# Score mask moved from a PSUM-seeding matmul to an fp32 tensor added on VectorE, with the second matrix's demodulation scheduled one step earlier

A Trainium2 kernel in raw Bass, reviewed for correctness before it was run.

## The reference

~~~python
import numpy as np
import jax
import jax.numpy as jnp
def _softmax(x, axis=-1):
    return jax.nn.softmax(x, axis=axis)
def _gelu(x):
    return jax.nn.gelu(x, approximate=True)
def _silu(x):
    return jax.nn.silu(x)
def _sigmoid(x):
    return jax.nn.sigmoid(x)
def _layernorm(x, axis=-1, eps=1e-05):
    m = jnp.mean(x, axis=axis, keepdims=True)
    v = jnp.var(x, axis=axis, keepdims=True)
    return (x - m) / jnp.sqrt(v + eps)
def _scatter_add(tgt, idx, src, axis=0):
    return tgt.at[idx].add(src)
def _segment_sum(src, seg, n):
    return jax.ops.segment_sum(src, seg, n)
kernel_name = 'mk_cond_resid_d2_seqx_r2_f69f0a'
def setup_inputs(seed: int=0):
    np.random.seed(seed)
    _w = jnp.asarray
    def _rec_inputs():
        import jax
        import jax.numpy as jnp
        _rk = jax.random.key(seed)
        x = 7.22e-05 + 1 * jax.random.normal(jax.random.fold_in(_rk, 1), (128, 128, 512), jnp.float32)
        _lenS = 128 - jax.random.randint(jax.random.fold_in(_rk, 7), (128,), 0, max(1, 128 // 4) + 1, jnp.int32)
        _lenS2 = 128 - jax.random.randint(jax.random.fold_in(_rk, 8), (128,), 0, max(1, 128 // 4) + 1, jnp.int32)
        cond_512 = 0.0061147 + 1.02565 * jax.random.normal(jax.random.fold_in(_rk, 11), (128, 256), jnp.float32)
        return (x, cond_512)
    x, cond_512 = _rec_inputs()
    def _L0_cond_setup():
        import jax, jax.numpy as jnp
        import numpy as np
        import math
        HEAD_NUM = 16
        EPS = 1e-08
        def modulated_linear(x, s, aff_w, aff_b, w, b):
            style = s @ aff_w.T + aff_b
            w_mod = w[None, :, :] * style[:, None, :]
            demod = jax.lax.rsqrt(jnp.sum(w_mod * w_mod, axis=2) + EPS)
            w_mod = w_mod * demod[:, :, None]
            return jnp.einsum('bni,boi->bno', x, w_mod) + b
        key = jax.random.key(seed)
        ks = jax.random.split(key, 6)
        B, N, F, S = (8, 512, 512, 256)
        return {'x': jax.random.normal(ks[0], (B, N, F), dtype=jnp.float32), 's': jax.random.normal(ks[1], (B, S), dtype=jnp.float32), 'k_aff_w': jax.random.normal(ks[2], (F, S), dtype=jnp.float32) * 0.02, 'k_aff_b': jnp.ones((F,), dtype=jnp.float32), 'k_w': jax.random.normal(ks[3], (F, F), dtype=jnp.float32) * 0.02, 'k_b': jnp.zeros((F,), dtype=jnp.float32), 'o_aff_w': jax.random.normal(ks[4], (F, S), dtype=jnp.float32) * 0.02, 'o_aff_b': jnp.ones((F,), dtype=jnp.float32), 'o_w': jax.random.normal(ks[5], (F, F), dtype=jnp.float32) * 0.02, 'o_b': jnp.zeros((F,), dtype=jnp.float32)}
    _L0_cond_all = _L0_cond_setup()
    _L0_cond_in = {k: v for k, v in _L0_cond_all.items() if k in ('k_aff_w', 'k_aff_b', 'k_w', 'k_b', 'o_aff_w', 'o_aff_b', 'o_w', 'o_b')}
    del _L0_cond_all
    def _L1_cond_setup():
        import jax, jax.numpy as jnp
        import numpy as np
        W_DIM = 256
        CLAMP = 256.0
        key = jax.random.key(seed)
        ks = jax.random.split(key, 6)
        B, L, C = (8, 4096, 512)
        return {'x': jax.random.normal(ks[0], (B, L, C), dtype=jnp.float32), 'w': jax.random.normal(ks[1], (B, W_DIM), dtype=jnp.float32), 'weight': jax.random.normal(ks[2], (C, C), dtype=jnp.float32), 'bias': jax.random.normal(ks[3], (C,), dtype=jnp.float32), 'affine_w': jax.random.normal(ks[4], (C, W_DIM), dtype=jnp.float32), 'affine_b': jnp.ones((C,), dtype=jnp.float32)}
    _L1_cond_all = _L1_cond_setup()
    _L1_cond_in = {k: v for k, v in _L1_cond_all.items() if k in ('weight', 'bias', 'affine_w', 'affine_b')}
    del _L1_cond_all
    return {'x': x, 'cond_512': cond_512, 'L0_cond_k_aff_w': _L0_cond_in['k_aff_w'], 'L0_cond_k_aff_b': _L0_cond_in['k_aff_b'], 'L0_cond_k_w': _L0_cond_in['k_w'], 'L0_cond_k_b': _L0_cond_in['k_b'], 'L0_cond_o_aff_w': _L0_cond_in['o_aff_w'], 'L0_cond_o_aff_b': _L0_cond_in['o_aff_b'], 'L0_cond_o_w': _L0_cond_in['o_w'], 'L0_cond_o_b': _L0_cond_in['o_b'], 'L1_cond_weight': _L1_cond_in['weight'], 'L1_cond_bias': _L1_cond_in['bias'], 'L1_cond_affine_w': _L1_cond_in['affine_w'], 'L1_cond_affine_b': _L1_cond_in['affine_b']}
def reference(x, cond_512, L0_cond_k_aff_w, L0_cond_k_aff_b, L0_cond_k_w, L0_cond_k_b, L0_cond_o_aff_w, L0_cond_o_aff_b, L0_cond_o_w, L0_cond_o_b, L1_cond_weight, L1_cond_bias, L1_cond_affine_w, L1_cond_affine_b):
    import jax
    import jax.numpy as jnp
    def _L0_cond_ref(x, s, k_aff_w, k_aff_b, k_w, k_b, o_aff_w, o_aff_b, o_w, o_b):
        import jax, jax.numpy as jnp
        import numpy as np
        import math
        HEAD_NUM = 16
        EPS = 1e-08
        def modulated_linear(x, s, aff_w, aff_b, w, b):
            style = s @ aff_w.T + aff_b
            w_mod = w[None, :, :] * style[:, None, :]
            demod = jax.lax.rsqrt(jnp.sum(w_mod * w_mod, axis=2) + EPS)
            w_mod = w_mod * demod[:, :, None]
            return jnp.einsum('bni,boi->bno', x, w_mod) + b
        B, N, F = x.shape
        H = HEAD_NUM
        D = F // H
        kx = modulated_linear(x, s, k_aff_w, k_aff_b, k_w, k_b)
        kx = kx.reshape(B, N, H, D)
        q = k = v = kx
        scores = jnp.einsum('bnhd,bnjd->bnhj', q, k) / math.sqrt(D)
        A = jax.nn.softmax(scores, axis=-1)
        out = jnp.einsum('bnhj,bnjd->bnhd', A, v).reshape(B, N, F)
        out = modulated_linear(out, s, o_aff_w, o_aff_b, o_w, o_b)
        return out
    def _L1_cond_ref(x, w, weight, bias, affine_w, affine_b):
        import jax, jax.numpy as jnp
        import numpy as np
        W_DIM = 256
        CLAMP = 256.0
        B, L, C = x.shape
        gain = 1.0 / np.sqrt(W_DIM).astype(np.float32)
        styles = w @ (affine_w * gain).T + affine_b
        ws = weight[None, :, :] * styles[:, None, :]
        dcoefs = jax.lax.rsqrt(jnp.sum(ws * ws, axis=2) + 1e-08)
        xm = x * styles[:, None, :]
        y = jnp.einsum('blc,oc->blo', xm, weight)
        y = y * dcoefs[:, None, :]
        y = jnp.clip(y + bias, -CLAMP, CLAMP)
        return y
    x = x + _L0_cond_ref(x, cond_512, L0_cond_k_aff_w, L0_cond_k_aff_b, L0_cond_k_w, L0_cond_k_b, L0_cond_o_aff_w, L0_cond_o_aff_b, L0_cond_o_w, L0_cond_o_b)
    x = x + _L1_cond_ref(x, cond_512, L1_cond_weight, L1_cond_bias, L1_cond_affine_w, L1_cond_affine_b)
    return x
_drawn_inputs = setup_inputs
def setup_inputs(seed=0):
    import zlib
    import numpy as np
    out = dict(_drawn_inputs(seed))
    spreads = {'L0_cond_k_aff_b': (1.0, 0.2),
     'L0_cond_k_b': (0.0, 0.1),
     'L0_cond_o_aff_b': (1.0, 0.2),
     'L0_cond_o_b': (0.0, 0.1),
     'L1_cond_affine_b': (1.0, 0.2)}
    factors = {}
    for name, (base, spread) in spreads.items():
        noise = np.random.default_rng([zlib.crc32(name.encode()), seed]).standard_normal(out[name].shape)
        drawn = base * np.exp(spread * noise) if base else spread * noise
        out[name] = jnp.asarray(drawn.astype(out[name].dtype))
    for name, factor in factors.items():
        out[name] = (out[name] * factor).astype(out[name].dtype)
    return out
~~~

## The kernel before

This version passed the check below.

Parts that the change does not touch are left out, as marked.

~~~python
from contextlib import ExitStack
import concourse.bass as bass
from concourse import mybir
F32 = mybir.dt.float32
F32R = mybir.dt.float32r
BF16 = mybir.dt.bfloat16
ALU = mybir.AluOpType
ACT = mybir.ActivationFunctionType
AX_X = mybir.AxisListType.X
P = 128
HD = 32
EPS = 1e-8
CLAMP = 256.0
MASKED = -1e30
K_STYLE, O_STYLE, L_STYLE, K_DEMOD, O_DEMOD, L_DEMOD = range(6)
K_MAT, O_MAT, L_MAT = range(3)
BANK_K = (1, 2, 0, 1)
BANK_O = (2, 0, 1, 2)
BANK_L = (2, 0, 1, 0)
BANK_KN = (3, 3, 5, 3)
BANK_ITEMS = (4, 5, 3, 5)
BANK_ATTN = (4, 4, 4, 4)
BANK_OUT = (3, 4, 5, 3)
BANK_X = (5, 3, 4, 0)
BANK_AFF = (0, 1)
BANK_STYLE = 2
BANK_W = (0, 1, 2, 0)
BANK_NORM = 1
def modulated_chain_kernel(nc, x, cond, k_aff_w, k_aff_b, k_w, k_b, o_aff_w, o_aff_b, o_w, o_b,
                           l_w, l_b, l_aff_w, l_aff_b, out):
    B, N, F = x.shape
    S = cond.shape[1]
    C = F // P
    GB = 512 // N
    G = B // GB
    SC = S // P
    H = F // HD
    STRIPS = P // HD
    QUADS = P // HD
    PAIR = HD // H
    Q = HD // PAIR // QUADS
    SCALE = 1.0 / float(HD) ** 0.5
    GAIN = 1.0 / float(S) ** 0.5
    assert N == P and B == P and C == 4 and GB == 4 and Q == 4 and G % 2 == 0
    assert HD == 32 and PAIR * H == HD
    with ExitStack() as ctx:
        def sb(name, shape, dt=F32):
            return ctx.enter_context(nc.sbuf_tensor(name, shape, dt))
        def sem(name):
            return ctx.enter_context(nc.semaphore(name))
        w_high = [sb(f"w_high{m}", [P, C, F], F32R) for m in range(3)]
        w_low = [sb(f"w_low{m}", [P, C, F], F32R) for m in range(3)]
        mods = sb("mods", [P, 6, C, B])
        bias = sb("bias", [P, 6, C])
        ident = sb("ident", [P, P])
        same_lhs = sb("same_lhs", [P, QUADS, PAIR, H], BF16)
        same_rhs = sb("same_rhs", [P, Q * STRIPS, PAIR, H], BF16)
        x_in = sb("x_in", [P, GB, F])
        x_res = [sb(f"x_res{p}", [P, C, GB, N]) for p in range(2)]
        xm = sb("xm", [P, 2, GB * N])
        xm_high = sb("xm_high", [P, C, GB * N], F32R)
        xm_low = sb("xm_low", [P, C, GB * N], F32R)
        keys = sb("keys", [P, C, GB, N])
        keys_strip = sb("keys_strip", [P, GB, 32, H])
        keys_spread = sb("keys_spread", [P, STRIPS, HD * H])
        keys_item = sb("keys_item", [P, Q, P])
        row_max = sb("row_max", [P, Q * STRIPS])
        row_sum = sb("row_sum", [P, Q * STRIPS])
        row_inv = sb("row_inv", [P, Q * STRIPS])
        soft = sb("soft", [P, Q * STRIPS, HD])
        probs = sb("probs", [P, Q * STRIPS, HD])
        probs_spread = sb("probs_spread", [P, QUADS, Q * STRIPS * HD])
        attn_nat = sb("attn_nat", [P, H, HD])
        attn = sb("attn", [P, C, N])
        attn_high = sb("attn_high", [P, C, GB, N], F32R)
# ... lines 76 to 82 left out
        ps_scores = ctx.enter_context(nc.psum_tensor("ps_scores", [P, Q * STRIPS, HD], F32))
        ps_attn = ctx.enter_context(nc.psum_tensor("ps_attn", [P, Q, P], F32))
        ps_gen = [ctx.enter_context(nc.psum_tensor(f"ps_gen{i}", [P, 512], F32)) for i in range(6)]
        small_loaded = sem("small_loaded")
        aff_loaded = [sem(f"aff_loaded{m}") for m in range(3)]
        w_loaded = [sem(f"w_loaded{m}") for m in range(3)]
        const_step = sem("const_step")
        small_turned = sem("small_turned")
        small_kept = sem("small_kept")
# ... lines 92 to 101 left out
        norm_kept = sem("norm_kept")
        norm_step = sem("norm_step")
        root_made = sem("root_made")
        mods_ready = sem("mods_ready")
        x_loaded = sem("x_loaded")
        x_turned = sem("x_turned")
        xm_made = sem("xm_made")
        x_res_made = sem("x_res_made")
        xm_high_made = sem("xm_high_made")
        xm_low_made = sem("xm_low_made")
        keys_summed = sem("keys_summed")
        keys_made = sem("keys_made")
        keys_turned = sem("keys_turned")
        keys_strip_made = sem("keys_strip_made")
        items_turned = sem("items_turned")
        keys_spread_made = sem("keys_spread_made")
        keys_item_made = sem("keys_item_made")
        scores_ready = sem("scores_ready")
        max_made = sem("max_made")
        shifted = sem("shifted")
        exp_made = sem("exp_made")
        sum_made = sem("sum_made")
        sum_inverted = sem("sum_inverted")
        soft_made = sem("soft_made")
        probs_made = sem("probs_made")
        probs_spread_made = sem("probs_spread_made")
        attn_summed = sem("attn_summed")
        attn_nat_made = sem("attn_nat_made")
        attn_turned = sem("attn_turned")
        attn_styled = sem("attn_styled")
        attn_high_made = sem("attn_high_made")
        attn_low_made = sem("attn_low_made")
        o_summed = sem("o_summed")
        x1_made = sem("x1_made")
        x1m_made = sem("x1m_made")
        x1m_high_made = sem("x1m_high_made")
        x1m_low_made = sem("x1m_low_made")
# ... lines 139 to 146 left out
        def over_n(ap, groups):
            return ap.unsqueeze(2).to_broadcast([P, groups, N])
        def batches(t):
            return bass.ds(GB * t, GB) if not isinstance(t, int) else slice(GB * t, GB * t + GB)
        def starts(t):
            return isinstance(t, int) and t == 0
        def column(n):
            return bass.ds(n, 1) if not isinstance(n, int) else slice(n, n + 1)
        def wait(eng, semaphore, value):
            if not isinstance(value, int) or value > 0:
                eng.wait_ge(semaphore, value)
        def whole_run(iteration):
            iteration(0, 0)
# ... lines 160 to 165 left out
        def parts(t):
            if not isinstance(t, int):
                return True, True, True, True
            return t < G, t + 1 < G, 1 <= t <= G, 2 <= t <= G + 1
        def flat(tile):
            dims = " ".join("abc"[:len(tile.shape) - 1])
            return tile[:] if len(tile.shape) == 2 else tile[:].rearrange(f"p {dims} -> p ({dims})")
# ... lines 173 to 185 left out
        def _(sp):
# ... lines 187 to 190 left out
            def load_matrix(m):
                aff, w = ((k_aff_w, k_w), (o_aff_w, o_w), (l_aff_w, l_w))[m]
                wait(sp, aff_turned, SC * m if m == L_MAT else 0)
                sp.dma_start(aff_nat[m], aff.rearrange("(c p) s -> p c s", p=P)).then_inc(aff_loaded[m], 16)
                wait(sp, w_turned, C * m if m == L_MAT else 0)
                sp.dma_start(w_nat[m], w.rearrange("(c p) f -> p c f", p=P)).then_inc(w_loaded[m], 16)
            load_matrix(K_MAT)
            def load_x(t):
                wait(sp, x_turned, C * t)
                sp.dma_start(x_in[:], x[batches(t)].rearrange("b n f -> n b f")).then_inc(x_loaded, 16)
            def store_out(t):
                sp.wait_ge(x_out_made, GB * t + GB)
                sp.dma_start(out[batches(t)].rearrange("b n f -> n b f"), x_out[:]).then_inc(out_stored, 16)
            def spread_keys(t, b):
                n = GB * t + b
                sp.wait_ge(keys_strip_made, n + 1)
                if b != 1:
                    wait(sp, scores_ready, n)
                for s in range(STRIPS):
                    strip = slice(HD * s, HD * s + HD)
                    sp.dma_start(keys_spread[strip, s, :], keys_strip[strip, b].rearrange("p n h -> p (n h)"))\
                      .then_inc(keys_spread_made, 16)
            def spread_probs(t, b):
                n = GB * t + b
                sp.wait_ge(probs_made, n + 1)
                wait(sp, attn_summed, n)
                for s in range(QUADS):
                    quad = slice(HD * s, HD * s + HD)
                    sp.dma_start(probs_spread[quad, s, :], probs[quad].rearrange("p k h -> p (k h)"))\
                      .then_inc(probs_spread_made, 16)
            load_x(0)
            load_matrix(O_MAT)
            sp.wait_ge(spread_zeroed, 1)
            spread_keys(0, 0)
            def iteration(t, p):
                attends, first, _, way_out = parts(t)
                if first and isinstance(t, int) and t == 0:
                    load_x(1)
                for b in range(GB):
# ... lines 230 to 236 left out
                        load_matrix(L_MAT)
                    if b == 1 and way_out:
                        store_out(t - 2)
                    if b == 2 and (not isinstance(t, int) or t + 2 < G):
                        load_x(t + 2)
                    if first and b == GB - 1:
                        spread_keys(t + 1, 0)
            loop = whole_run(iteration)
            loop(sp)
            for t in range(G - 2, G + 2):
                iteration(t, t % 2)
            sp.wait_ge(out_stored, 16 * G)
        @block.gpsimd
        def _(pool):
            nc.gpsimd.memset(ident[:], 0.0).then_inc(const_step, 1)
            pool.wait_ge(const_step, 1)
            nc.gpsimd.affine_select(out=ident[:], in_=ident[:], compare_op=ALU.not_equal, fill=1.0, base=0,
                                    pattern=[[-1, P]], channel_multiplier=1).then_inc(const_step, 1)
            for mask, first, value in ((same_lhs, 0.0, 1.0), (same_rhs, MASKED, 0.0)):
                nc.gpsimd.memset(mask[:], first).then_inc(const_step, 1)
                pool.wait_ge(const_step, 3 if mask is same_lhs else 5)
                nc.gpsimd.affine_select(out=mask[:], in_=mask[:], compare_op=ALU.not_equal, fill=value, base=0,
                                        pattern=[[0, mask.shape[1]], [-1, PAIR], [0, H]],
                                        channel_multiplier=1).then_inc(const_step, 1)
            nc.gpsimd.memset(keys_spread[:], 0.0).then_inc(spread_zeroed, 1)
            def x_low(t, c):
                pool.wait_ge(xm_high_made, C * t + c + 1)
                wait(pool, keys_summed, C * t)
                nc.gpsimd.tensor_tensor(xm_low[:, c, :], xm[:, c % 2, :], xm_high[:, c, :],
                                        ALU.subtract).then_inc(xm_low_made, 1)
            def normalise(t, b):
                pool.wait_ge(sum_inverted, GB * t + b + 1)
                nc.gpsimd.tensor_tensor(soft[:], soft[:], row_inv[:].unsqueeze(2).to_broadcast(soft.shape),
                                        ALU.mult).then_inc(soft_made, 1)
            def attn_split(t, b):
                pool.wait_ge(attn_high_made, GB * t + b + 1)
                wait(pool, o_summed, C * t)
                nc.gpsimd.tensor_tensor(attn_low[:, :, b, :], attn[:], attn_high[:, :, b, :],
                                        ALU.subtract).then_inc(attn_low_made, 1)
            def x1_low(t, c):
                pool.wait_ge(x1m_high_made, C * t + c + 1)
                nc.gpsimd.tensor_tensor(x1m_low[:, c, :], x1m[:, c % 2, :], x1m_high[:, c, :],
                                        ALU.subtract).then_inc(x1m_low_made, 1)
            def x2_add(t, c):
                pool.wait_ge(y_clipped, C * t + c + 1)
                nc.gpsimd.tensor_tensor(x1[:, c], y[:, c % 2], x1[:, c], ALU.add).then_inc(x2_made, 1)
            for c in range(C):
                x_low(0, c)
            nc.gpsimd.memset(probs_spread[:], 0.0).then_inc(spread_zeroed, 1)
            def iteration(t, p):
                attends, first, last, way_out = parts(t)
                for b in range(GB):
                    if b == 2 and first:
                        x_low(t + 1, 2)
                        x_low(t + 1, 3)
# ... lines 292 to 321 left out
        def _(act):
# ... lines 323 to 330 left out
            def w_round(m):
                for i in range(C):
# ... lines 333 to 335 left out
                    nc.scalar.activation(w_sq[m][:, i, :], ps_gen[BANK_W[i]][:], ACT.Square).then_inc(w_squared, 1)
            def norm_root(m):
                act.wait_ge(norm_kept, m + 1)
                wait(act, mods_ready, m)
                nc.scalar.activation(root[m], mods[:, K_DEMOD + m], ACT.Sqrt).then_inc(root_made, 1)
            def x_keep(t, c, p):
                act.wait_ge(xm_made, C * t + c + 1)
                wait(act, keys_summed, C * t)
                nc.scalar.activation(xm_high[:, c, :], xm[:, c % 2, :], ACT.Copy).then_inc(xm_high_made, 1)
                wait(act, x1_made, C * (t - 2) + c + 1 if not isinstance(t, int) or t >= 2 else 0)
                ins = nc.scalar.activation(x_res[p][:, c].rearrange("p b n -> p (b n)"), ps_gen[BANK_X[c]][:],
                                           ACT.Identity, bias=bias[:, 3 + O_MAT, c:c + 1])
                ins.then_inc(x_res_made, 1)
            def keys_keep(t, c):
                act.wait_ge(keys_summed, C * t + c + 1)
                if isinstance(t, int) and t == 0:
                    act.wait_ge(mods_ready, K_MAT + 1)
                wait(act, keys_turned, GB * t)
                for b in range(GB):
                    ins = nc.scalar.activation(keys[:, c, b, :], ps_gen[BANK_K[c]][:, N * b:N * (b + 1)],
# ... lines 356 to 358 left out
            def items_keep(t, b):
                act.wait_ge(items_turned, GB * t + b + 1)
                wait(act, attn_summed, GB * t + b)
                nc.scalar.activation(flat(keys_item), ps_gen[BANK_ITEMS[b]][:], ACT.Copy)\
                  .then_inc(keys_item_made, 1)
            def exp(t, b):
                act.wait_ge(shifted, GB * t + b + 1)
                nc.scalar.activation(soft[:], soft[:], ACT.Exp, scale=SCALE).then_inc(exp_made, 1)
            def attn_round(t, b):
                act.wait_ge(attn_styled, GB * t + b + 1)
                wait(act, o_summed, C * t)
                nc.scalar.activation(attn_high[:, :, b, :], attn[:], ACT.Copy).then_inc(attn_high_made, 1)
            def x1_round(t, c):
                act.wait_ge(x1m_made, C * t + c + 1)
                wait(act, l_summed, C * t)
                nc.scalar.activation(x1m_high[:, c, :], x1m[:, c % 2, :], ACT.Copy).then_inc(x1m_high_made, 1)
            def y_scale(t, c):
                act.wait_ge(l_summed, C * t + c + 1)
                wait(act, x2_made, C * t + c - 1)
                for b in range(GB):
                    ins = nc.scalar.activation(y[:, c % 2, b, :], ps_gen[BANK_L[c]][:, N * b:N * (b + 1)],
# ... lines 380 to 382 left out
            def out_keep(t, b):
                act.wait_ge(x2_turned, GB * t + b + 1)
                if b == 0:
                    wait(act, out_stored, 16 * t)
                nc.scalar.activation(x_out[:, b, :], ps_gen[BANK_OUT[b]][:], ACT.Copy).then_inc(x_out_made, 1)
            style_keep(K_MAT)
# ... lines 389 to 394 left out
            def iteration(t, p):
                attends, first, last, way_out = parts(t)
                for b in range(GB):
# ... lines 398 to 403 left out
                    if b == 2 and attends:
                        attn_round(t, 0)
                    if b == 3 and first:
                        keys_keep(t + 1, 2)
                        keys_keep(t + 1, 3)
# ... lines 409 to 414 left out
                    if b == 0 and starts(t):
                        style_keep(O_MAT)
                        w_round(O_MAT)
                    if b == 1 and starts(t):
                        style_keep(L_MAT)
                        w_round(L_MAT)
                    if b == 1 and way_out:
                        for i in range(GB):
                            out_keep(t - 2, i)
                    if b == 1 and last:
                        x1_round(t - 1, 0)
                        x1_round(t - 1, 1)
                    if b == 1 and first:
                        x_keep(t + 1, 0, 1 - p)
                        x_keep(t + 1, 1, 1 - p)
                    if b == 1 and last:
                        x1_round(t - 1, 2)
                    if b == 1 and first:
                        x_keep(t + 1, 2, 1 - p)
                    if b == 2 and last:
                        x1_round(t - 1, 3)
                    if b == 2 and attends:
                        attn_round(t, 1)
                    if b == 2 and first:
                        keys_keep(t + 1, 0)
                        keys_keep(t + 1, 1)
                    if b == 3 and starts(t):
                        norm_root(O_MAT)
                        norm_root(L_MAT)
                        act.wait_ge(mods_ready, L_MAT + 1)
                    if b == 3 and last:
                        y_scale(t - 1, 0)
                    if b == 3 and attends:
                        attn_round(t, 2)
                    if b == 3 and last:
                        y_scale(t - 1, 1)
            loop = whole_run(iteration)
            loop(act)
            for t in range(G - 2, G + 2):
                iteration(t, t % 2)
        @block.vector
        def _(dve):
            dve.wait_ge(small_turned, 1)
            nc.vector.tensor_copy(cond_t, ps_gen[4][:, 0:SC * B].rearrange("p (s b) -> p s b", s=SC)).then_inc(small_kept, 1)
            dve.wait_ge(small_turned, 2)
            nc.vector.tensor_copy(flat(bias), ps_attn[:, 0, 0:6 * C])\
              .then_inc(small_kept, 2)
            def aff_keep(m):
                for s in range(SC):
                    dve.wait_ge(aff_turned, SC * m + s + 1)
                    wait(dve, style_summed, m)
                    nc.vector.tensor_copy(aff_t[:, s, :], ps_gen[BANK_AFF[s]][:]).then_inc(aff_kept, 1)
            def style_square(m):
                dve.wait_ge(style_made, m + 1)
                wait(dve, norm_summed, m)
                nc.vector.tensor_tensor(style_sq, mods[:, K_STYLE + m], mods[:, K_STYLE + m], ALU.mult)\
                  .then_inc(style_squared, 1)
            def w_split(m):
                for i in range(C):
                    dve.wait_ge(w_squared, C * m + i + 1)
                    nc.vector.tensor_tensor(w_low[m][:, i, :], ps_gen[BANK_W[i]][:], w_high[m][:, i, :],
                                            ALU.subtract).then_inc(w_low_made, 1)
            def norm_keep(m):
                dve.wait_ge(norm_summed, m + 1)
                nc.vector.tensor_scalar(mods[:, K_DEMOD + m],
                                        ps_gen[BANK_NORM][:].rearrange("p (c b) -> p c b", c=C), EPS, None,
                                        ALU.add).then_inc(norm_kept, 1)
            def demodulate(m):
                norm = mods[:, K_DEMOD + m]
                dve.wait_ge(root_made, m + 1)
                nc.vector.reciprocal(root[m], root[m]).then_inc(norm_step, 1)
                dve.wait_ge(norm_step, 4 * m + 1)
                nc.vector.tensor_tensor(newton[m], root[m], root[m], ALU.mult).then_inc(norm_step, 1)
                dve.wait_ge(norm_step, 4 * m + 2)
                nc.vector.tensor_tensor(newton[m], newton[m], norm, ALU.mult).then_inc(norm_step, 1)
                dve.wait_ge(norm_step, 4 * m + 3)
                nc.vector.tensor_scalar(newton[m], newton[m], -0.5, 1.5, ALU.mult, ALU.add).then_inc(norm_step, 1)
                dve.wait_ge(norm_step, 4 * m + 4)
                nc.vector.tensor_tensor(norm, newton[m], root[m], ALU.mult).then_inc(mods_ready, 1)
            def x_style(t, c):
                dve.wait_ge(x_turned, C * t + c + 1)
                wait(dve, xm_low_made, C * t + c - 1)
                nc.vector.tensor_tensor(xm[:, c % 2, :].rearrange("p (b n) -> p b n", b=GB),
                                        ps_gen[BANK_X[c]][:].rearrange("p (b n) -> p b n", b=GB),
                                        over_n(mods[:, K_STYLE, c, batches(t)], GB),
                                        ALU.mult).then_inc(xm_made, 1)
            def shift(t, b):
                n = GB * t + b
                dve.wait_ge(scores_ready, n + 1)
                nc.vector.tensor_reduce(row_max[:], ps_scores[:], AX_X, ALU.max).then_inc(max_made, 1)
                dve.wait_ge(max_made, n + 1)
                nc.vector.tensor_tensor(soft[:], ps_scores[:], row_max[:].unsqueeze(2).to_broadcast(soft.shape),
                                        ALU.subtract).then_inc(shifted, 1)
            def row_sums(t, b):
                n = GB * t + b
                dve.wait_ge(exp_made, n + 1)
                nc.vector.tensor_reduce(row_sum[:], soft[:], AX_X, ALU.add).then_inc(sum_made, 1)
                dve.wait_ge(sum_made, n + 1)
                nc.vector.reciprocal(row_inv[:], row_sum[:]).then_inc(sum_inverted, 1)
            def probs_block(t, b):
                dve.wait_ge(soft_made, GB * t + b + 1)
                wait(dve, probs_spread_made, 64 * (GB * t + b))
                nc.vector.transpose(flat(probs), flat(soft)).then_inc(probs_made, 1)
            def keys_block(t, b):
                dve.wait_ge(keys_turned, GB * t + b + 1)
                wait(dve, items_turned, GB * (t - 1) + b + 1 if not isinstance(t, int) or t > 0 else 0)
                nc.vector.transpose(keys_strip[:, b].rearrange("p n h -> p h n"),
                                    ps_gen[BANK_KN[b]][:].rearrange("p (h d) -> p h d", h=H))\
                  .then_inc(keys_strip_made, 1)
            def attn_block(t, b):
                n = GB * t + b
                dve.wait_ge(attn_summed, n + 1)
                wait(dve, attn_turned, n)
                nc.vector.transpose(attn_nat[:], ps_attn[:].rearrange("p q (n h) -> p h (q n)", h=H))\
                  .then_inc(attn_nat_made, 1)
            def attn_style(t, b):
                dve.wait_ge(attn_turned, GB * t + b + 1)
                wait(dve, attn_low_made, GB * t + b)
                nc.vector.tensor_tensor(
                    attn[:], ps_gen[BANK_ATTN[b]][:].rearrange("p (c n) -> p c n", c=C),
                    mods[:, O_STYLE, :, column(GB * t + b)].to_broadcast([P, C, N]),
                    ALU.mult).then_inc(attn_styled, 1)
            def x1_add(t, c, p):
                dve.wait_ge(o_summed, C * t + c + 1)
                dve.wait_ge(x_res_made, C * t + c + 1)
                wait(dve, x2_turned, GB * t)
                for b in range(GB):
                    ins = nc.vector.scalar_tensor_tensor(
# ... lines 543 to 546 left out
            def x1_style(t, c):
                dve.wait_ge(x1_made, C * t + c + 1)
                wait(dve, x1m_low_made, C * t + c - 1)
                nc.vector.tensor_tensor(x1m[:, c % 2, :].rearrange("p (b n) -> p b n", b=GB), x1[:, c],
                                        over_n(mods[:, L_STYLE, c, batches(t)], GB),
# ... lines 552 to 564 left out
            def iteration(t, p):
# ... lines 566 to 569 left out
                for b in range(GB):
# ... lines 571 to 600 left out
                    if b < 2 and starts(t):
                        style_square(O_MAT + b)
                        w_split(O_MAT + b)
                    if b == 1 and last:
                        x1_make(0)
                    if b == 2 and last:
                        x1_style(t - 1, 3)
                    if b == 3 and first:
                        keys_block(t + 1, 0)
                    if before:
                        attn_style(n_t, n_b)
                    if b == 0 and way_out:
                        y_clip(t - 2, 2)
                        y_clip(t - 2, 3)
                    if b == 1 and last:
                        x1_make(1)
                    if b == 1 and first:
                        x_style(t + 1, 0)
                        x_style(t + 1, 1)
                    if b == 1 and last:
                        x1_make(2)
                    if b == 1 and first:
                        x_style(t + 1, 2)
                    if b == 3 and starts(t):
                        demodulate(O_MAT)
                        demodulate(L_MAT)
                        dve.wait_ge(mods_ready, L_MAT + 1)
                    if b == 3 and last:
                        y_clip(t - 1, 0)
            loop = whole_run(iteration)
            loop(dve)
            for t in range(G - 2, G + 2):
                iteration(t, t % 2)
        @block.tensor
        def _(pe):
            pe.wait_ge(const_step, 6)
            pe.wait_ge(small_loaded, 16 * 7)
            for s in range(SC):
                ins = nc.tensor.transpose(ps_gen[4][:, B * s:B * (s + 1)], cond_nat[:, P * s:P * (s + 1)], ident[:])
            ins.then_inc(small_turned, 1)
            nc.tensor.transpose(ps_attn[:, 0, 0:6 * C], bias_rows, ident[0:6 * C, 0:6 * C])\
              .then_inc(small_turned, 1)
            drained = [None] * len(ps_gen)
            def take(bank, reader, count):
                if drained[bank]:
                    pe.wait_ge(*drained[bank])
                drained[bank] = (reader, count)
                return ps_gen[bank]
            def aff_turn(m):
                pe.wait_ge(aff_loaded[m], 16)
                for s in range(SC):
                    ps = take(BANK_AFF[s], aff_kept, SC * m + s + 1)
                    for c in range(C):
                        ins = nc.tensor.transpose(ps[:, P * c:P * (c + 1)],
                                                  aff_nat[m][:, c, P * s:P * (s + 1)], ident[:])
                    ins.then_inc(aff_turned, 1)
            def style_sum(m):
                pe.wait_ge(aff_kept, SC * (m + 1))
                pe.wait_ge(small_kept, 3)
                ps = take(BANK_STYLE, style_made, m + 1)
                for c in range(C):
                    for s in range(SC):
                        ins = nc.tensor.matmul(ps[:, B * c:B * (c + 1)], aff_t[:, s, P * c:P * (c + 1)],
                                               cond_t[:, s, :], start=(s == 0), stop=(s == SC - 1))
                ins.then_inc(style_summed, 1)
            def w_turn(m):
                pe.wait_ge(w_loaded[m], 16)
                for i in range(C):
                    ps = take(BANK_W[i], w_low_made, C * m + i + 1)
# ... lines 670 to 673 left out
            def norm_sum(m):
                pe.wait_ge(w_squared, C * (m + 1))
                pe.wait_ge(style_squared, m + 1)
                ps = take(BANK_NORM, norm_kept, m + 1)
                for o in range(C):
                    for i in range(C):
                        ins = nc.tensor.matmul(ps[:, B * o:B * (o + 1)], w_sq[m][:, i, P * o:P * (o + 1)],
                                               style_sq[:, i, :], start=(i == 0), stop=(i == C - 1))
                ins.then_inc(norm_summed, 1)
            def x_turn(t, c):
                if c == 0:
                    pe.wait_ge(x_loaded, 16 * t + 16)
                ps = take(BANK_X[c], x_res_made, C * t + c + 1)
                for b in range(GB):
                    ins = nc.tensor.transpose(ps[:, N * b:N * (b + 1)], x_in[:, b, P * c:P * (c + 1)], ident[:])
                ins.then_inc(x_turned, 1)
            def project(ps, m, c, high, low, part_ready=None):
                for i in range(C):
                    if part_ready:
                        pe.wait_ge(part_ready[0], part_ready[1] + i + 1)
                    for k, (w, a) in enumerate(((w_high[m], high), (w_low[m], high), (w_high[m], low))):
                        ins = nc.tensor.matmul(ps[:], w[:, i, P * c:P * (c + 1)], a(i),
                                               start=(i == 0 and k == 0), stop=(i == C - 1 and k == 2))
                return ins
            def k_project(t, c):
                project(take(BANK_K[c], keys_made, C * t + c + 1), K_MAT, c, lambda i: xm_high[:, i, :],
                        lambda i: xm_low[:, i, :], (xm_low_made, C * t) if c == 0 else None)\
                    .then_inc(keys_summed, 1)
            def keys_turn(t, b):
                pe.wait_ge(keys_made, C * t + C)
                ps = take(BANK_KN[b], keys_strip_made, GB * t + b + 1)
                for c in range(C):
                    ins = nc.tensor.transpose(ps[:, P * c:P * (c + 1)], keys[:, c, b, :], ident[:])
                ins.then_inc(keys_turned, 1)
            def block_items(b, k, count):
                return keys_strip[:, b, PAIR * k:PAIR * (k + count), :].rearrange("p n h -> p (n h)")
            def scores(t, b):
                n = GB * t + b
                pe.wait_ge(keys_spread_made, 64 * n + 64)
                wait(pe, shifted, n)
                nc.tensor.matmul(ps_scores[:], flat(same_lhs), flat(same_rhs),
                                 start=True, stop=False, skip_group_check=True)
                for q in range(Q):
                    for c in range(QUADS):
                        k = QUADS * q + c
                        ins = nc.tensor.matmul(ps_scores[HD * c:HD * (c + 1), STRIPS * q:STRIPS * (q + 1), :],
                                               block_items(b, k, 1), keys_spread[:, :, HD * k:HD * (k + 1)],
                                               start=False, stop=True, skip_group_check=True)
                ins.then_inc(scores_ready, 1)
            def items_turn(t, b):
                ps = take(BANK_ITEMS[b], keys_item_made, GB * t + b + 1)
                for q in range(Q):
                    ins = nc.tensor.transpose(ps[:, P * q:P * (q + 1)], block_items(b, QUADS * q, QUADS), ident[:])
                ins.then_inc(items_turned, 1)
            def attend(t, b):
                n = GB * t + b
                pe.wait_ge(keys_item_made, n + 1)
                pe.wait_ge(probs_spread_made, 64 * n + 64)
                wait(pe, attn_nat_made, n)
                for q in range(Q):
                    for s in range(STRIPS):
                        k = STRIPS * q + s
                        ins = nc.tensor.matmul(ps_attn[HD * s:HD * (s + 1), q, :],
                                               keys_item[:, q, HD * s:HD * (s + 1)],
                                               probs_spread[:, :, HD * k:HD * (k + 1)], start=True, stop=True)
                ins.then_inc(attn_summed, 1)
            def attn_turn(t, b):
                pe.wait_ge(attn_nat_made, GB * t + b + 1)
                ps = take(BANK_ATTN[b], attn_styled, GB * t + b + 1)
                for c in range(C):
                    ins = nc.tensor.transpose(ps[:, P * c:P * (c + 1)], flat(attn_nat)[:, P * c:P * (c + 1)],
                                              ident[:])
                ins.then_inc(attn_turned, 1)
            def o_project(t, c):
                if c == 0:
                    pe.wait_ge(attn_low_made, GB * t + GB)
                project(take(BANK_O[c], x1_made, C * t + c + 1), O_MAT, c,
                        lambda i: attn_high[:, i].rearrange("p b n -> p (b n)"),
                        lambda i: attn_low[:, i].rearrange("p b n -> p (b n)")).then_inc(o_summed, 1)
            def l_project(t, c):
                project(take(BANK_L[c], y_made, C * t + c + 1), L_MAT, c, lambda i: x1m_high[:, i, :],
                        lambda i: x1m_low[:, i, :], (x1m_low_made, C * t) if c == 0 else None)\
                    .then_inc(l_summed, 1)
            def x2_turn(t, b):
                if b == 0:
                    pe.wait_ge(x2_made, C * t + C)
                ps = take(BANK_OUT[b], x_out_made, GB * t + b + 1)
                for c in range(C):
# ... lines 762 to 768 left out
            norm_sum(K_MAT)
            pe.wait_ge(w_low_made, C)
            for c in range(C):
                k_project(0, c)
# ... lines 773 to 849 left out
_INS = ["x", "cond_512", "L0_cond_k_aff_w", "L0_cond_k_aff_b", "L0_cond_k_w", "L0_cond_k_b",
        "L0_cond_o_aff_w", "L0_cond_o_aff_b", "L0_cond_o_w", "L0_cond_o_b",
        "L1_cond_weight", "L1_cond_bias", "L1_cond_affine_w", "L1_cond_affine_b"]
def kernel(**inputs):
# ... lines 854 to 858 left out
    for name in _INS:
        a = _np.ascontiguousarray(inputs[name])
        arrays[f"in_{name}_dram"] = a
        args.append(nc.dram_tensor(f"in_{name}_dram", a.shape, mybir.dt.from_np(a.dtype), kind="ExternalInput").ap())
    shape = inputs["x"].shape
    args.append(nc.dram_tensor("out_dram", shape, F32, kind="ExternalOutput").ap())
# ... lines 865 to 868 left out
~~~

## The change

The block-pair mask was produced by an extra bf16 matmul that seeded `ps_scores` before the score matmuls accumulated onto it. This version builds an fp32 `mask` once on GpSimd, lets each score matmul stand alone with `start=True, stop=True`, and adds the mask while VectorE drains PSUM into `soft`. The max and the subtraction then run from SBUF, so `ps_scores` is released to TensorE after a single read (`scores_masked`). The root and Newton step of the O matrix move from `b == 3` to `b == 2` of the first iteration to spread that work.

~~~diff
--- before.py
+++ after.py
@@ -2,9 +2,8 @@
 import concourse.bass as bass
 from concourse import mybir
 F32 = mybir.dt.float32
 F32R = mybir.dt.float32r
-BF16 = mybir.dt.bfloat16
 ALU = mybir.AluOpType
 ACT = mybir.ActivationFunctionType
 AX_X = mybir.AxisListType.X
 P = 128
@@ -52,10 +51,9 @@
         w_low = [sb(f"w_low{m}", [P, C, F], F32R) for m in range(3)]
         mods = sb("mods", [P, 6, C, B])
         bias = sb("bias", [P, 6, C])
         ident = sb("ident", [P, P])
-        same_lhs = sb("same_lhs", [P, QUADS, PAIR, H], BF16)
-        same_rhs = sb("same_rhs", [P, Q * STRIPS, PAIR, H], BF16)
+        mask = sb("mask", [P, Q * STRIPS, PAIR, H])
         x_in = sb("x_in", [P, GB, F])
         x_res = [sb(f"x_res{p}", [P, C, GB, N]) for p in range(2)]
         xm = sb("xm", [P, 2, GB * N])
         xm_high = sb("xm_high", [P, C, GB * N], F32R)
@@ -116,8 +114,9 @@
         items_turned = sem("items_turned")
         keys_spread_made = sem("keys_spread_made")
         keys_item_made = sem("keys_item_made")
         scores_ready = sem("scores_ready")
+        scores_masked = sem("scores_masked")
         max_made = sem("max_made")
         shifted = sem("shifted")
         exp_made = sem("exp_made")
         sum_made = sem("sum_made")
@@ -251,14 +250,17 @@
             nc.gpsimd.memset(ident[:], 0.0).then_inc(const_step, 1)
             pool.wait_ge(const_step, 1)
             nc.gpsimd.affine_select(out=ident[:], in_=ident[:], compare_op=ALU.not_equal, fill=1.0, base=0,
                                     pattern=[[-1, P]], channel_multiplier=1).then_inc(const_step, 1)
-            for mask, first, value in ((same_lhs, 0.0, 1.0), (same_rhs, MASKED, 0.0)):
-                nc.gpsimd.memset(mask[:], first).then_inc(const_step, 1)
-                pool.wait_ge(const_step, 3 if mask is same_lhs else 5)
-                nc.gpsimd.affine_select(out=mask[:], in_=mask[:], compare_op=ALU.not_equal, fill=value, base=0,
-                                        pattern=[[0, mask.shape[1]], [-1, PAIR], [0, H]],
-                                        channel_multiplier=1).then_inc(const_step, 1)
+            nc.gpsimd.memset(mask[:], 0.0).then_inc(const_step, 1)
+            for quad in range(QUADS):
+                rows = mask[HD * quad:HD * (quad + 1)]
+                for side in (1, -1):
+                    pool.wait_ge(const_step, 3 + 2 * quad + (side < 0))
+                    nc.gpsimd.affine_select(out=rows, in_=rows, compare_op=ALU.is_ge, fill=MASKED,
+                                            base=0 if side > 0 else H - 1,
+                                            pattern=[[0, Q * STRIPS], [-side * H, PAIR], [0, H]],
+                                            channel_multiplier=side).then_inc(const_step, 1)
             nc.gpsimd.memset(keys_spread[:], 0.0).then_inc(spread_zeroed, 1)
             def x_low(t, c):
                 pool.wait_ge(xm_high_made, C * t + c + 1)
                 wait(pool, keys_summed, C * t)
@@ -434,13 +436,14 @@
                     if b == 2 and last:
                         x1_round(t - 1, 3)
                     if b == 2 and attends:
                         attn_round(t, 1)
+                    if b == 2 and starts(t):
+                        norm_root(O_MAT)
                     if b == 2 and first:
                         keys_keep(t + 1, 0)
                         keys_keep(t + 1, 1)
                     if b == 3 and starts(t):
-                        norm_root(O_MAT)
                         norm_root(L_MAT)
                         act.wait_ge(mods_ready, L_MAT + 1)
                     if b == 3 and last:
                         y_scale(t - 1, 0)
@@ -497,14 +500,18 @@
                 nc.vector.tensor_tensor(xm[:, c % 2, :].rearrange("p (b n) -> p b n", b=GB),
                                         ps_gen[BANK_X[c]][:].rearrange("p (b n) -> p b n", b=GB),
                                         over_n(mods[:, K_STYLE, c, batches(t)], GB),
                                         ALU.mult).then_inc(xm_made, 1)
+            dve.wait_ge(const_step, 3 + 2 * QUADS)
             def shift(t, b):
                 n = GB * t + b
                 dve.wait_ge(scores_ready, n + 1)
-                nc.vector.tensor_reduce(row_max[:], ps_scores[:], AX_X, ALU.max).then_inc(max_made, 1)
+                nc.vector.tensor_tensor(soft[:], ps_scores[:], mask[:].rearrange("p k n h -> p k (n h)"),
+                                        ALU.add).then_inc(scores_masked, 1)
+                dve.wait_ge(scores_masked, n + 1)
+                nc.vector.tensor_reduce(row_max[:], soft[:], AX_X, ALU.max).then_inc(max_made, 1)
                 dve.wait_ge(max_made, n + 1)
-                nc.vector.tensor_tensor(soft[:], ps_scores[:], row_max[:].unsqueeze(2).to_broadcast(soft.shape),
+                nc.vector.tensor_tensor(soft[:], soft[:], row_max[:].unsqueeze(2).to_broadcast(soft.shape),
                                         ALU.subtract).then_inc(shifted, 1)
             def row_sums(t, b):
                 n = GB * t + b
                 dve.wait_ge(exp_made, n + 1)
@@ -620,10 +627,11 @@
                     if b == 1 and last:
                         x1_make(2)
                     if b == 1 and first:
                         x_style(t + 1, 2)
+                    if b == 2 and starts(t):
+                        demodulate(O_MAT)
                     if b == 3 and starts(t):
-                        demodulate(O_MAT)
                         demodulate(L_MAT)
                         dve.wait_ge(mods_ready, L_MAT + 1)
                     if b == 3 and last:
                         y_clip(t - 1, 0)
@@ -632,9 +640,9 @@
             for t in range(G - 2, G + 2):
                 iteration(t, t % 2)
         @block.tensor
         def _(pe):
-            pe.wait_ge(const_step, 6)
+            pe.wait_ge(const_step, 2)
             pe.wait_ge(small_loaded, 16 * 7)
             for s in range(SC):
                 ins = nc.tensor.transpose(ps_gen[4][:, B * s:B * (s + 1)], cond_nat[:, P * s:P * (s + 1)], ident[:])
             ins.then_inc(small_turned, 1)
@@ -709,17 +717,15 @@
                 return keys_strip[:, b, PAIR * k:PAIR * (k + count), :].rearrange("p n h -> p (n h)")
             def scores(t, b):
                 n = GB * t + b
                 pe.wait_ge(keys_spread_made, 64 * n + 64)
-                wait(pe, shifted, n)
-                nc.tensor.matmul(ps_scores[:], flat(same_lhs), flat(same_rhs),
-                                 start=True, stop=False, skip_group_check=True)
+                wait(pe, scores_masked, n)
                 for q in range(Q):
                     for c in range(QUADS):
                         k = QUADS * q + c
                         ins = nc.tensor.matmul(ps_scores[HD * c:HD * (c + 1), STRIPS * q:STRIPS * (q + 1), :],
                                                block_items(b, k, 1), keys_spread[:, :, HD * k:HD * (k + 1)],
-                                               start=False, stop=True, skip_group_check=True)
+                                               start=True, stop=True)
                 ins.then_inc(scores_ready, 1)
             def items_turn(t, b):
                 ps = take(BANK_ITEMS[b], keys_item_made, GB * t + b + 1)
                 for q in range(Q):
~~~

## The check

The check is the build for the chip, then a run in the instruction-level simulator with its race detector on. The run must end, and the outputs must be finite and agree with the reference within bounds. The ways it can end:

A. it passes
B. a data race: two accesses to the same memory (SBUF, PSUM or DRAM) that nothing orders, a PSUM bank conflict among them
C. a semaphore race: a wait that different increments can meet, or an increment or clear that is not ordered with a wait and can change what the wait sees
D. deadlock or hang: instructions wait on each other for ever, whether the build finds the cycle, the simulator stops, or the run times out
E. NaN or inf turns up in an output or on the way
F. wrong values: finite, but they differ from the reference by more than the check allows
G. a read of memory that was never written or still holds another tile's data, or an access out of bounds
H. the build refuses the kernel: no space, an operand or instruction that the hardware rules do not allow, or a check of the builder such as low-precision accumulation
I. the chip stops the program with an error

## The review, before the run

**Mask contents.** A score row inside a quad is `n*16 + h`, and a column is `n'*16 + h'`.
- With `side = 1` the kept condition is `p - 16*pair >= 0`, which masks pair 1 for rows 0..15.
- With `side = -1` it is `15 - p + 16*pair >= 0`, which masks pair 0 for rows 16..31.
- Together they give exactly `n == n'`, provided the partition index counts from the start of `rows`. Counted absolutely, quads 1 to 3 would be fully masked, the softmax would go uniform and the values would be wrong. The per-quad loop with constant bases relies on the relative reading, which is the natural one for an operand.

**`const_step`.** The `ident` memset and select give 1 and 2, and the `mask` memset gives 3. Eight selects then take it to 11. Waits in the loop are 3, 4, 5 … 10, each equal to everything issued so far.
- VectorE waits for `3 + 2 * QUADS` = 11 before any `shift`. Pool needs nothing from VectorE to get there, so this adds no cycle.
- TensorE now waits for 2, which needs only `ident`. The following `mask` memset is not separated from the `ident` select by a wait. Both come from Pool in queue order, and `xm_low_made` already relies on intermediate counts of one Pool stream.

**PSUM.** `ps_scores` is 16*32*4 = 2 KiB, one bank.
- The 16 matmuls cover 4 quadrants by 4 column groups, so every element is written.
- Each later `start=True` in a quadrant clears written-bits but not data, as the Trainium skill's "PSUM — Partial Sum Buffer" page says. Nothing accumulates afterwards, so no partial sum is lost.
- `attend` already uses this pattern on `ps_attn` without `skip_group_check`.

**`ps_scores` reuse.** The only reader is now the masking `tensor_tensor`, which increments `scores_masked` once per n. `wait(pe, scores_masked, n)` before scores n covers all n earlier drains. The later max and subtract read `soft`, so the weaker release is enough.

**`soft`.** Add, then `wait_ge(scores_masked, n + 1)`, reduce, then `wait_ge(max_made, n + 1)`, in-place subtract. Each read-after-write has its wait.
- The first write used to sit behind the `max_made` wait. Now it follows only `scores_ready`, while the previous `probs_block` read `soft` on the same engine.
- That is a write after a read within one in-order VectorE queue. ACT's and Pool's uses of `soft` are closed by the earlier `soft_made` wait. It is a hazard only if the detector demands a semaphore for this case.
- This is the place that deserves the least trust.

**Moved demodulation.**
- `norm_root(O_MAT)` needs `norm_kept >= 2`. `style_square(L_MAT)` waits for `norm_summed >= 2`, and bank 1 must be drained by `norm_kept` before the L weight turns reuse it. VectorE's O `norm_keep` therefore has to precede the `b == 1` `w_split(L_MAT)`, so ACT's new wait at `b == 2` can be met.
- `demodulate(O_MAT)` waits for ACT to pass `attn_round(t, 1)`, whose `attn_style` comes earlier in VectorE's own `b == 2` step.
- `norm_step` runs 5..8 for O and 9..12 for L, and `mods_ready` still goes O then L.
- `root[m]` and `newton[m]` seem to be views of other buffers whose definitions are not shown. An overlap with data still live at `b == 2` cannot be excluded, though both are indexed by m.

**Numerics.** An unmasked score plus 0.0 is exact, and a masked one becomes about -1e30, whose exp is 0. Every row keeps 16 valid columns, so no sum is zero.

**Space.** `mask` adds 2048 bytes per partition and 1280 are removed, a net 768. The tensors, with the hidden ones inferred, come to about 205 KiB. The skill's "SBUF — State Buffer" page gives about 208 KiB usable.

**Operands.** Shapes agree at `[P, 16, 32]`. Only one input comes from PSUM, and all SBUF inputs start at partition 0. The quad slices start at 0, 32, 64 and 96.

Chances: A 74%, B 10%, C 2%, D 4%, E 1%, F 5%, G 1%, H 2%, I 1%.

Forecast: A.

## The result

The version failed with a data race.

~~~text
RaceCondition: Serialization hazard (Pool instruction with Q7 core 0 writing SBUF partitions 96-111 then Pool instruction with Q7 core 6 writing SBUF partitions 96-111): the earlier instruction is Pool instruction #16 and engine Pool is only synchronized with Pool instructions through #15 when the current instruction issues; two Q7 cores both reading, or both writing, the same 16 SBUF partitions at the same time can corrupt data and hang the Pool engine (seen on trn2 hardware). Make the Pool engine wait for the earlier instruction's completion before it issues the current one.
Earlier instruction:
I-479 :  PL TensorScalarAffineSelect out=[dt.float32@mask_set+49152:[[512, 32], [1, 512]]] in=[R[Pool_val_-246811958_480], dt.float32@mask_set+49152:[[512, 32], [1, 512]]] base=15 pattern=[[0, 16], [16, 2], [0, 16]] channel_multiplier=-1 compare_op=AluOpType.is_ge fill_value=nan  update:S[const_step]++1
Current instruction:
I-482 :  PL Memset out=[dt.float32@keys_spread_set:[[2048, 128], [1, 2048]]] mode=Const constant=0  update:S[spread_zeroed]++1
~~~

## The repair

A later version passed the same check. Against the failing version:

~~~diff
--- before.py
+++ after.py
@@ -254,18 +254,19 @@
             nc.gpsimd.memset(mask[:], 0.0).then_inc(const_step, 1)
             for quad in range(QUADS):
                 rows = mask[HD * quad:HD * (quad + 1)]
                 for side in (1, -1):
                     pool.wait_ge(const_step, 3 + 2 * quad + (side < 0))
                     nc.gpsimd.affine_select(out=rows, in_=rows, compare_op=ALU.is_ge, fill=MASKED,
                                             base=0 if side > 0 else H - 1,
                                             pattern=[[0, Q * STRIPS], [-side * H, PAIR], [0, H]],
                                             channel_multiplier=side).then_inc(const_step, 1)
+            pool.wait_ge(const_step, 3 + 2 * QUADS)
             nc.gpsimd.memset(keys_spread[:], 0.0).then_inc(spread_zeroed, 1)
             def x_low(t, c):
                 pool.wait_ge(xm_high_made, C * t + c + 1)
                 wait(pool, keys_summed, C * t)
                 nc.gpsimd.tensor_tensor(xm_low[:, c, :], xm[:, c % 2, :], xm_high[:, c, :],
                                         ALU.subtract).then_inc(xm_low_made, 1)
             def normalise(t, b):
                 pool.wait_ge(sum_inverted, GB * t + b + 1)
                 nc.gpsimd.tensor_tensor(soft[:], soft[:], row_inv[:].unsqueeze(2).to_broadcast(soft.shape),
@@ -499,18 +500,19 @@
                 wait(dve, xm_low_made, C * t + c - 1)
                 nc.vector.tensor_tensor(xm[:, c % 2, :].rearrange("p (b n) -> p b n", b=GB),
                                         ps_gen[BANK_X[c]][:].rearrange("p (b n) -> p b n", b=GB),
                                         over_n(mods[:, K_STYLE, c, batches(t)], GB),
                                         ALU.mult).then_inc(xm_made, 1)
             dve.wait_ge(const_step, 3 + 2 * QUADS)
             def shift(t, b):
                 n = GB * t + b
                 dve.wait_ge(scores_ready, n + 1)
+                wait(dve, probs_made, n)
                 nc.vector.tensor_tensor(soft[:], ps_scores[:], mask[:].rearrange("p k n h -> p k (n h)"),
                                         ALU.add).then_inc(scores_masked, 1)
                 dve.wait_ge(scores_masked, n + 1)
                 nc.vector.tensor_reduce(row_max[:], soft[:], AX_X, ALU.max).then_inc(max_made, 1)
                 dve.wait_ge(max_made, n + 1)
                 nc.vector.tensor_tensor(soft[:], soft[:], row_max[:].unsqueeze(2).to_broadcast(soft.shape),
                                         ALU.subtract).then_inc(shifted, 1)
             def row_sums(t, b):
                 n = GB * t + b
~~~

## Which parts matter

Each of these was run through the same check:

- only the part of the repair at lines 263 to 263 (from `nc.gpsimd.memset(keys_spread[:], 0.0).then_inc(spread_zeroed, 1)`) of the failing version: failed with a data race ("RaceCondition: Single-core race (core 0) / WRITE(soft) without proper synchronization with prior op READ(soft) which is DVE instruction #92, but this WRITE is only synchronized with DVE instructions through #91. / Prior Instruction I-2267 : DVE StreamTranspose wait:S[probs_spread_made]>=256 out=[dt.float32@probs_set:[[512, 128], [1, 512]]] in=[dt.float32@soft_set:[[512, 128], [1, 512]]]  update:S[probs_made]++1")
- only the part of the repair at lines 508 to 508 (from `nc.vector.tensor_tensor(soft[:], ps_scores[:], mask[:].rearrange("p k `) of the failing version: failed with a data race, as before

## Why

The change leaves two orderings out, one on GpSimd and one on VectorE. The check reports the GpSimd one first.

**The reported race.** The old masks were built by selects over whole tensors of 128 partitions. The new loop works on `rows = mask[HD * quad:HD * (quad + 1)]`, which is 32 partitions.

In the message the earlier instruction has `mask_set+49152` with a row step of 512, and 49152 / 512 = 96. With `base=15` (`H - 1`) and `channel_multiplier=-1`, it is the last select: `quad` 3, `side` -1. The tool says that Q7 core 0 writes partitions 96-111 there. So cores seem to be counted from the operand's start partition; that reading is inferred from the message.

The next Pool instruction is `nc.gpsimd.memset(keys_spread[:], 0.0)` over all 128 partitions. In it, core 6 writes partitions 96-111. Two different cores can then write the same 16 partitions at once. The tensors differ and no byte is shared; the hazard is about partitions.

The last Pool wait before this is the one for the last select: `3 + 2 * 3 + 1` = 10. It covers the two `ident` steps, the `mask` memset and seven selects. The eighth select makes the count 11, and Pool does not wait for 11. That fits "only synchronized with Pool instructions through #15" when the earlier one is #16.

The `mask` memset likewise follows the `ident` select without a wait, and the repaired version keeps that and passes. Both span all 128 partitions, so the same core serves the same partitions in each.

**The second race.** The run with only the Pool line repaired shows it. The prior access is the transpose in `probs_block`, which reads `soft`. Its wait is `probs_spread_made` >= 256 = 64 * 4, so it belongs to n = 4. The message says that a later write of `soft` is synchronized only up to the instruction before it.

The writing instruction is not printed. By the code it is the new masked add in `shift`. Before the change, `shift` first wrote `row_max`, then waited on `max_made`, and only then wrote `soft`. That self-wait covered the earlier transpose. Now the first write of `soft` follows only `dve.wait_ge(scores_ready, n + 1)`. TensorE's `scores` waits for `keys_spread_made` and `scores_masked`; by the message, these did not order the write after that transpose. Part of SP's order of `spread_keys` against `spread_probs`, which waits on `probs_made`, is left out.

**The repair.** `pool.wait_ge(const_step, 3 + 2 * QUADS)` waits for 11, that is, for the last select to complete before the memset issues. `wait(dve, probs_made, n)` waits for the n earlier transposes, and at n = 0 it is skipped. Both wait on increments carried by the earlier instruction itself, so both create a real order.

Each line alone still fails with a data race, and both together pass. So both are needed. The run with only the second line is reported as "as before" without message text; that it is the same Pool pair is the natural reading.

**Not part of the fault.** The mask pattern and values, the separate score matmuls with `start=True`, the `scores_masked` release, the `pe.wait_ge(const_step, 2)` and the moved `norm_root` and `demodulate` all remain in the passing version.

The evidence does not settle why the second report falls at n = 4 and not earlier. Other VectorE self-waits in the first iteration may cover the earlier blocks, but part of that order is left out.

## On a chip

For the Pool pair, it can go wrong according to the tool message, which says that two Q7 cores writing the same 16 partitions at once can corrupt data and hang the Pool engine, seen on trn2 hardware. For `soft`, nothing shown settles it: the Trainium skill's "VectorE: DVE Perf Modes" page reports stale same-engine read-after-write without a semaphore, but measures no write after a read.

## The review in hindsight

The review forecast A and gave B 10%. It missed the first fault at "Both come from Pool in queue order". That assumed queue order is enough between Pool instructions, and the remark was applied only to the harmless `ident`/`mask` pair.

It counted the waits as "3, 4, 5 … 10" and the final count as 11, but did not ask which Pool instruction comes next without waiting for 11. The code shows `memset(keys_spread[:], 0.0)` directly after the last 32-partition select. The Trainium skill's "GPSIMD Engine Reference" page says consecutive Pool instructions are no barrier between Q7 cores. That core 0 serves partitions 96-111 of such an operand is shown only by the tool; the page itself gives those partitions to core 6 in every instruction, so the page alone does not mark this pair as a fault. The missing wait and the change from 128-partition to 32-partition operands could be seen in the code.

The second fault it found exactly: "The first write used to sit behind the `max_made` wait. Now it follows only `scores_ready`". It qualified this with "It is a hazard only if the detector demands a semaphore for this case." and named it the place of least trust, yet forecast A. The run with only the Pool line repaired shows that it does. Having no line that closed this suspicion, it should have given B far more weight.

## What to carry to other kernels

When a GpSimd instruction changes from all 128 partitions to a slice that starts elsewhere, look at its unwaited Pool neighbours, even on unrelated tensors: different Q7 cores may then serve the same 16 partitions, and queue order does not separate them. When a buffer's first write moves ahead of a same-engine wait, find what that wait also ordered, including earlier reads of the buffer by the same engine. Here the check did not accept queue order alone for a VectorE write after a VectorE read of the same buffer.
